# A change to a kernel

A Trainium2 kernel in Tile. Each change is traced through the code before it is run; then its result is given, and at the end why.

## The inputs

From the reference program:

~~~python
kernel_name = 'mk_gnn_preln_d2_gnn_r8_118a41'
~~~

The reference program's inputs, by name, type and shape:

~~~text
x: float32 [12500, 128]
src: int32 [200000]
dst: int32 [200000]
edge_attr_50: float32 [200000, 50]
L0_gnn_W_rel: float32 [128, 128]
L0_gnn_W_root: float32 [128, 128]
L0_gnn_b_rel: float32 [128]
L1_gnn_We1: float32 [50, 128]
L1_gnn_be1: float32 [128]
L1_gnn_We2: float32 [128, 128]
L1_gnn_be2: float32 [128]
L1_gnn_Wn1: float32 [128, 128]
L1_gnn_bn1: float32 [128]
L1_gnn_Wn2: float32 [128, 128]
L1_gnn_bn2: float32 [128]
~~~

## The kernel

This version passes the check below. Parts that the changes do not touch are left out, as marked.

~~~python
import math
from contextlib import ExitStack
import concourse.bass as bass
import concourse.tile as tile
from concourse import mybir
from concourse.bass import ds
from concourse.masks import make_identity
from concourse._compat import with_exitstack
F32 = mybir.dt.float32
I32 = mybir.dt.int32
AF = mybir.ActivationFunctionType
ALU = mybir.AluOpType
AX = mybir.AxisListType
PSUM = bass.MemoryType.PSUM
DRAM = bass.MemoryType.DRAM
P = 128
D = 128
GT = 8
GE = GT * P
W = 128
WG = 512
GL = 4
NB = 4
HB = 6
OB = 3
EG = 2
XB = 4
FB = 4
EP = 51
EPS = 1e-5
def batches_of(n_nodes):
    batches = []
    n0 = 0
    while n0 < n_nodes:
        nt = min(NB, (n_nodes - n0) // P)
        rows = P if nt else n_nodes - n0
        nt = max(nt, 1)
        batches.append((n0, rows, nt))
        n0 += rows * nt
    return batches
def last_groups(n_nodes, n_edges):
    ng = -(-n_edges // GE)
    groups = []
    for end in range(NB * P, n_nodes + NB * P, NB * P):
        share = min(end / n_nodes, 1.0)
        edges = share * n_edges + 5 * math.sqrt(n_edges * share * (1 - share)) + 16
        groups.append(min(ng - 1, -(-math.ceil(edges) // GE) - 1))
    return groups
def starts_needed(n_nodes, n_edges):
    ng = -(-n_edges // GE)
    need = [0] * ng
    for b, e in enumerate(last_groups(n_nodes, n_edges)):
        for g in range(e + 1, ng):
            need[g] = min((b + 1) * NB * P, n_nodes)
    return need
@with_exitstack
def kernel_body(
    ctx: ExitStack,
    tc: tile.TileContext,
    n_edges: int,
    x: bass.AP,
    src_t: bass.AP,
    dst_t: bass.AP,
    ef_t: bass.AP,
    need: bass.AP,
    w_rel_t: bass.AP,
    w_root_t: bass.AP,
    b_rel: bass.AP,
    we1: bass.AP,
    be1: bass.AP,
    we2: bass.AP,
    be2: bass.AP,
    wn1: bass.AP,
    bn1: bass.AP,
    wn2: bass.AP,
    bn2: bass.AP,
    out: bass.AP,
):
    nc = tc.nc
    N = x.shape[0]
    EF = we1.shape[0]
    assert EF <= EP == ef_t.shape[0]
    NT = src_t.shape[1]
    NG = NT // GT
    NW = -(-N // WG)
    assert NG <= 512 and N + W <= NW * WG
    ready = last_groups(N, n_edges)
    NBT = len(ready)
    batches = [(b * NB * P, min(NB, -(-(N - b * NB * P) // P))) for b in range(NBT)]
    FG = min(NG, NBT + FB)
    def rows_of(ap, n0, rows, nt):
        return ap[n0 : n0 + rows * nt, :].rearrange("(t p) d -> p t d", p=rows)
    def all_rows(t, rows, nt):
        return t.unsqueeze(1).to_broadcast([P, NB, D])[:rows, :nt, :]
    const = ctx.enter_context(tc.tile_pool(name="const", bufs=1))
    dram = ctx.enter_context(tc.tile_pool(name="dram", bufs=1, space=DRAM))
    def single(shape, name, dtype=F32):
        return const.tile(shape, dtype, name=name)
    h0_d = dram.tile([N, D], F32, name="h0_d")
    h1_d = dram.tile([N, D], F32, name="h1_d")
    agg = single([P, NW * WG], "agg")
    keep = single([P, -(-N // P), D], "keep")
    src_sb = single([P, NT], "src_sb", I32)
    rel = single([P, NG, GT], "rel")
    base_i = single([1, NG], "base_i", I32)
    bad_i = single([1, 1], "bad_i", I32)
    w_root_sb, w_rel_sb = single([D, D], "w_root_sb"), single([D, D], "w_rel_sb")
    we1_sb, we2_sb = single([EF, D], "we1_sb"), single([D, D], "we2_sb")
    wn1_sb, wn2_sb = single([D, D], "wn1_sb"), single([D, D], "wn2_sb")
    be1_sb, bn1_sb = single([D, 1], "be1_sb"), single([D, 1], "bn1_sb")
    be2_sb = single([P, D], "be2_sb")
    b_rel_r, bn2_r = single([1, NB, D], "b_rel_r"), single([1, NB, D], "bn2_r")
    ident, iota = single([P, P], "ident"), single([P, WG], "iota")
    eps, ones_c, ones_r = single([P, 1], "eps"), single([P, 1], "ones_c"), single([1, P], "ones_r")
    zero = single([P, 1], "zero")
    with (
        tc.tile_pool(name="fast", bufs=1) as fp,
        tc.tile_pool(name="fast_ps", bufs=1, space=PSUM) as pp,
    ):
        def many(n, shape, name, dtype=F32):
            return [fp.tile(shape, dtype, name=f"{name}{i}") for i in range(n)]
        base_f, need_f, count = (many(1, [1, NG], n)[0] for n in ("base_f", "need_f", "count"))
        inside_n, = many(1, [P, 1], "inside_n")
        total, = many(1, [1, 2], "total")
        hs = many(HB, [P, GT, D], "hs")
        oh = many(OB, [P, GT, W], "oh")
        ef = many(2, [P, EG * GE], "ef")
        dst_i = ef[1][:, :NT].bitcast(I32).rearrange("p (g t) -> p g t", t=GT)
        hid = many(2, [P, GT * P], "hid")
        st, mv = many(2, [P, NB, 6], "st"), many(2, [P, NB, 2], "mv")
        sd, rs, nm = many(2, [P, NB], "sd"), many(2, [P, NB], "rs"), many(2, [P, NB], "nm")
        stn, mvn = many(3, [P, NB, 6], "stn"), many(3, [P, NB, 2], "mvn")
        sdn, rsn, nmn = (many(3, [P, NB], n) for n in ("sdn", "rsn", "nmn"))
        xt = many(XB, [P, NB, D], "xt")
        hT = many(1, [P, NB, P], "hT")
        h0 = many(3, [P, NB, D], "h0")
        h1 = h0[:2]
        hid2 = many(1, [P, NB * P], "hid2")
        ot = xt[:3]
        assert NT <= EG * GE
        io_b, ap0, ap1, b3 = (pp.tile([P, WG], F32, name=f"bank{i}") for i in range(4))
        hp_b, wp_b = (pp.tile([P, 2 * WG], F32, name=f"pair{i}") for i in range(2))
        io, ap = io_b[:, :W], [ap0[:, :W], ap1[:, :W]]
        op = b3.rearrange("p (t d) -> p t d", d=D)
        wp = wp_b.rearrange("p (t d) -> p t d", d=D)
        tp = wp_b[:, :WG].rearrange("p (t d) -> p t d", d=P)
        rp = wp_b[:, WG:].rearrange("p (t d) -> p t d", d=D)
        b4 = hp_b[:, :WG]
        AB = len(ap)
        V, A, T, G, S = nc.vector, nc.scalar, nc.tensor, nc.gpsimd, nc.sync
        sems, counts, seen, done = {}, {}, {}, {}
        def inc(ins, sem, by=1):
            if sem not in sems:
                sems[sem], counts[sem] = tc.alloc_semaphore(f"s_{sem}"), 0
            ins.then_inc(sems[sem], by)
            counts[sem] += by
            return sem, counts[sem]
        def at(engine, *needs):
            best = {}
            for need_ in needs:
                if need_ is not None:
                    best[need_[0]] = max(best.get(need_[0], 0), need_[1])
            for sem, n in best.items():
                if n > seen.get((engine.engine, sem), 0):
                    seen[engine.engine, sem] = n
                    engine.wait_ge(sems[sem], n)
        tiles_of = [min(GT, -(-(n_edges - g * GE) // P)) for g in range(NG)]
        def fetch(layer, g):
            k = layer * NG + g
            at(G, done["src", 0 if g < 8 else 1], done.get(("ap", k - HB)))
            if layer:
                at(G, *(done["h1 out", b] for b in range(max(0, NBT - 2), NBT)))
            elif g >= FG:
                at(G, *(done["h0 out", b] for b in range(max(0, NBT - 3), NBT)))
            for t in range(tiles_of[g]):
                ins = G.indirect_dma_start(
                    out=hs[k % HB][:, t, :], out_offset=None,
                    in_=h1_d if layer else x if g < FG else h0_d,
                    in_offset=bass.IndirectOffsetOnAxis(
                        ap=src_sb[:, g * GT + t : g * GT + t + 1], axis=0
                    ),
                )
                done["hs", k] = inc(ins, f"hs{k % HB}", 16)
        def compare(layer, g):
            n = tiles_of[g]
            k = layer * NG + g
            at(V, done.get(("ap", k - OB)), done["rel"])
            return V.tensor_tensor(
                oh[k % OB][:, :n, :],
                io.unsqueeze(1).to_broadcast([P, n, W]),
                rel[:, g, :n].unsqueeze(2).to_broadcast([P, n, W]),
                ALU.is_equal,
            )
        def stats(xr, n, rows, st_, mv_, sd_, free):
            at(V, *free)
            for t in range(n):
                ins = V.bn_stats(st_[:rows, t, :], xr[:rows, t, :])
            at(V, inc(ins, "dve"))
            for t in range(n):
                ins = V.bn_aggr(mv_[:rows, t, :], st_[:rows, t, :])
            at(A, inc(ins, "dve"))
            ins = A.activation(sd_[:rows, :n], mv_[:rows, :n, 1], AF.Sqrt, bias=eps[:rows])
            return inc(ins, "act")
        def scales(n, rows, mv_, sd_, rs_, nm_, deviations):
            at(V, deviations)
            ins = V.reciprocal(rs_[:rows, :n], sd_[:rows, :n])
            at(V, inc(ins, "dve"))
            ins = V.scalar_tensor_tensor(
                nm_[:rows, :n], mv_[:rows, :n, 0], -1.0, rs_[:rows, :n], op0=ALU.mult, op1=ALU.mult
            )
            return inc(ins, "dve")
        def normalized(h, xr, n, rows, rs_, nm_):
            for t in range(n):
                ins = A.activation(
                    h[:rows, t, :], xr[:rows, t, :], AF.Relu,
                    bias=nm_[:rows, t : t + 1], scale=rs_[:rows, t : t + 1],
                )
            return inc(ins, "act")
        pending, later, clock = [], [], [0]
        def push(unit):
            clock[0] += 1
            unit[0]()
            while pending:
                pending.pop()()
            pending.append(unit[1])
            while later and later[0][0] <= clock[0]:
                later.pop(0)[1]()
        def norm(g, c):
            n = min(NB, tiles_of[g] - c * NB)
            xr = hs[g % HB][:, c * NB : (c + 1) * NB, :]
            dev = []
            def first():
                dev.append(stats(xr, n, P, st[c], mv[c], sd[c], (done["hs", g], done.get(("h", c)))))
            def second():
                at(A, scales(n, P, mv[c], sd[c], rs[c], nm[c], *dev))
                done["h", c] = done["h of", g] = normalized(xr, xr, n, P, rs[c], nm[c])
            return first, second
        def load(g):
            n = min(EG, NG - g)
            e = ef[g // EG % 2]
            at(S, done.get(("hp", g - EG - 1)), done["inside"])
            ins = S.dma_start(out=e[:EP, : n * GE], in_=ef_t[:, g * GE : (g + n) * GE])
            done["ef", g // EG] = inc(ins, f"ef{g // EG % 2}", 16)
        def hidden(g):
            n = tiles_of[g] * P
            at(T, done["ef", g // EG], done.get(("hid", g - 1)), done["const"])
            e = ef[g // EG % 2][:EF, g % EG * GE : (g % EG + 1) * GE]
            for c in range(0, n, WG):
                m = min(WG, n - c)
                ins = T.matmul(hp_b[:, c : c + m], we1_sb, e[:, c : c + m], start=True, stop=True)
            done["hp", g] = inc(ins, "pe")
            at(A, done["hp", g], done.get(("wp", g - 2)))
            ins = A.activation(hid[g % 2][:, :n], hp_b[:, :n], AF.Silu, bias=be1_sb)
            done["hid", g] = inc(ins, "act")
        def weigh(g):
            n = tiles_of[g]
            at(T, done["hid", g], done.get(("msg", g - 1)), done["keep", NBT - 1])
            for t in range(n):
                ins = T.matmul(
                    wp[:, t, :], hid[g % 2][:, t * P : (t + 1) * P], we2_sb, start=True, stop=True
                )
            done["wp", g] = inc(ins, "pe")
            compare(1, g)
            at(V, done["wp", g])
            w, h = wp[:, :n, :], hs[(NG + g) % HB][:, :n, :]
            ins = V.tensor_add(w, w, be2_sb.unsqueeze(1).to_broadcast([P, n, D]))
            at(V, inc(ins, "dve"), done["hs", NG + g])
            done["msg", g] = inc(V.tensor_mul(h, w, h), "dve")
        def scatter(layer, g):
            k = layer * NG + g
            if layer:
                at(T, done["msg", g])
            else:
                at(T, done["h of", g] if g < FG else done["hs", k], done["oh", k])
            at(T, done.get(("add", k - AB)))
            for t in range(tiles_of[g]):
                ins = T.matmul(
                    ap[k % AB], hs[k % HB][:, t, :], oh[k % OB][:, t, :],
                    start=(t == 0), stop=(t == tiles_of[g] - 1),
                )
            done["ap", k] = inc(ins, "pe")
        firsts = {}
        def add(layer, g):
            k = layer * NG + g
            if g % GL == 0:
                _, firsts[k] = nc.values_load_multi_w_load_instructions(
                    base_i[0:1, g : min(g + GL, NG)],
                    engines=[mybir.EngineType.DVE], min_val=0, max_val=N - 1,
                )
            at(V, done["ap", k], done.get(("add", k - 1)), done["agg"])
            window = agg[:, ds(firsts[k - g % GL][g % GL], W)]
            done["add", k] = inc(V.tensor_add(window, window, ap[k % AB]), "dve")
            return done["add", k]
        def node_dma(b, sb, dram_, sem, load, second=None):
            n0, nt = batches[b]
            whole = min(nt, (N - n0) // P)
            if whole:
                parts = [(S, sb[:, :whole, :], rows_of(dram_, n0, P, whole))]
            else:
                parts = []
            if whole < nt:
                left = N - n0 - whole * P
                parts.append((second or S, sb[:left, whole, :], dram_[n0 + whole * P : N, :]))
            for engine, chip, memory in parts:
                o, i = (chip, memory) if load else (memory, chip)
                last = inc(engine.dma_start(out=o, in_=i), sem, 16)
            return last
        def node_load(b):
            at(S, done.get(("kept", b - XB)))
            done["xt", b] = node_dma(b, xt[b % XB], x, f"xt{b % XB}", True)
        def node_root(b):
            n0, nt = batches[b]
            xr, h, i = xt[b % XB], h0[b % 3], b % 2
            dev = []
            def first():
                dev.append(
                    stats(xr, nt, P, stn[i], mvn[i], sdn[i], (done["xt", b], done.get(("h0", b - 2))))
                )
            def second():
                at(A, scales(nt, P, mvn[i], sdn[i], rsn[i], nmn[i], *dev))
                at(A, done.get(("h0 out", b - 3)), done.get(("tp", b - 3)))
                done["h0", b] = normalized(h, xr, nt, P, rsn[i], nmn[i])
                at(S, done["h0", b])
                done["h0 out", b] = node_dma(b, h, h0_d, f"h0out{b % 3}", False)
                at(T, done["h0", b], done.get(("hT", b - 1)), done["ident"])
                for t in range(nt):
                    ins = T.transpose(tp[:, t, :], h[:, t, :], ident)
                done["tp", b] = inc(ins, "pe")
                later.append((clock[0] + 2, lambda: node_root_b(b)))
            return first, second
        def node_root_b(b):
            n0, nt = batches[b]
            at(A, done["tp", b], done.get(("rp", b - 1)))
            done["hT", b] = inc(A.copy(hT[0][:, :nt, :], tp[:, :nt, :]), "act")
            later.append((clock[0] + 1, lambda: node_root_c(b)))
        def node_root_c(b):
            n0, nt = batches[b]
            at(T, done["hT", b], done.get(("kept", b - 1)), done["const"])
            for t in range(nt):
                ins = T.matmul(rp[:, t, :], hT[0][:, t, :], w_root_sb, start=True, stop=True)
            done["rp", b] = inc(ins, "pe")
            later.append((clock[0] + 2, lambda: node_root_d(b)))
        def node_root_d(b):
            n0, nt = batches[b]
            t0 = n0 // P
            at(V, done["rp", b])
            ins = V.tensor_add(keep[:, t0 : t0 + nt, :], rp[:, :nt, :], xt[b % XB][:, :nt, :])
            done["kept", b] = inc(ins, "dve")
            if b + XB < NBT:
                node_load(b + XB)
        def node_sum(b):
            n0, nt = batches[b]
            t0 = n0 // P
            at(T, done.get(("keep", b - 1)), done["const"], done["ones"])
            T.matmul(op[:, :nt, :], ones_r, b_rel_r[:, :nt, :], start=True, stop=False)
            at(T, done["add", ready[b]])
            for t in range(nt):
                s = n0 + t * P
                ins = T.matmul(
                    op[:, t, :], agg[:, s : s + P], w_rel_sb, start=False, stop=(t == nt - 1)
                )
            done["op", b] = inc(ins, "pe")
            at(V, done["op", b], done["kept", b])
            o = op[:, :nt, :]
            ins = V.tensor_add(o, o, keep[:, t0 : t0 + nt, :])
            done["dev", b] = stats(
                op, nt, P, stn[2], mvn[2], sdn[2], (inc(ins, "dve"), done.get(("h1", b - 1)))
            )
            ins = V.memset(agg[:, n0 : n0 + nt * P], 0.0)
            done["agg"] = inc(ins, "dve")
        def node_norm(b):
            n0, nt = batches[b]
            at(A, scales(nt, P, mvn[2], sdn[2], rsn[2], nmn[2], done["dev", b]))
            if b < 2:
                at(A, *(done["h0 out", b] for b in range(max(0, NBT - 3), NBT)))
            else:
                at(A, done["h1 out", b - 2], done["keep", b - 2])
            done["h1", b] = normalized(h1[b % 2], op, nt, P, rsn[2], nmn[2])
        def node_store(b):
            at(S, done["h1", b])
            if b == NBT - 1:
                at(A, done["h1", b])
            done["h1 out", b] = node_dma(b, h1[b % 2], h1_d, f"h1out{b % 2}", False, A)
        def node_keep(b):
            n0, nt = batches[b]
            t0 = n0 // P
            at(V, done["h1", b])
            ins = V.tensor_add(keep[:, t0 : t0 + nt, :], op[:, :nt, :], h1[b % 2][:, :nt, :])
            done["keep", b] = inc(ins, "dve")
        def node_hidden(b):
            n0, nt = batches[b]
            m = nt * P
            at(T, done["add", NG + ready[b]], done.get(("ot", b - 1)), done["keep", NBT - 1])
            ins = T.matmul(b3[:, :m], wn1_sb, agg[:, n0 : n0 + m], start=True, stop=True)
            at(A, inc(ins, "pe"), done.get(("out mm", b - 1)))
            ins = A.activation(hid2[0][:, :m], b3[:, :m], AF.Silu, bias=bn1_sb)
            done["hid2", b] = inc(ins, "act")
        def node_out(b):
            n0, nt = batches[b]
            t0 = n0 // P
            at(T, done["hid2", b])
            T.matmul(op[:, :nt, :], ones_r, bn2_r[:, :nt, :], start=True, stop=False)
            for t in range(nt):
                ins = T.matmul(
                    op[:, t, :], hid2[0][:, t * P : (t + 1) * P], wn2_sb,
                    start=False, stop=(t == nt - 1),
                )
            done["out mm", b] = inc(ins, "pe")
            at(V, done["out mm", b], done.get(("out", b - 3)))
            o = ot[b % 3][:, :nt, :]
            ins = V.tensor_add(o, op[:, :nt, :], keep[:, t0 : t0 + nt, :])
            done["ot", b] = inc(ins, "dve")
        def node_out_store(b):
            at(S, done["ot", b])
            if b == NBT - 1:
                at(A, done["ot", b])
            done["out", b] = node_dma(b, ot[b % 3], out, f"out{b % 3}", False, A)
        with tc.tile_critical():
            first = min(8, NG) * GT
            done["src", 0] = inc(S.dma_start(out=src_sb[:, :first], in_=src_t[:, :first]), "src0", 16)
            ins = S.dma_start(out=dst_i, in_=dst_t.rearrange("p (g t) -> p g t", t=GT))
            done["dst"] = inc(ins, "dst", 16)
            if first < NT:
                ins = S.dma_start(out=src_sb[:, first:], in_=src_t[:, first:])
            done["src", 1] = inc(ins, "src1", 16) if first < NT else done["src", 0]
            for b in range(min(XB, NBT)):
                node_load(b)
            done["need"] = inc(S.dma_start(out=need_f, in_=need), "need", 16)
            for t, ap_ in (
                (w_root_sb, w_root_t), (b_rel_r, b_rel.unsqueeze(1).to_broadcast([1, NB, D])),
                (w_rel_sb, w_rel_t), (we1_sb, we1), (we2_sb, we2),
                (wn1_sb, wn1), (wn2_sb, wn2), (be1_sb, be1), (bn1_sb, bn1),
                (be2_sb, be2.to_broadcast([P, D])),
                (bn2_r, bn2.unsqueeze(1).to_broadcast([1, NB, D])),
            ):
                done["const"] = inc(S.dma_start(out=t, in_=ap_), "const", 16)
            ins = G.iota(
                iota, pattern=[[1, WG]], base=0, channel_multiplier=0,
                allow_small_or_imprecise_dtypes=True,
            )
            done["iota"] = inc(ins, "pool")
# ... lines 442 to 478 left out
            def check_b():
                at(V, done["inside"])
                ins = V.tensor_scalar(total[:, 0:1], b4[0:1, :1], -1.0, float(n_edges), op0=ALU.mult, op1=ALU.add)
                at(V, inc(ins, "dve"))
                ins = V.tensor_add(total[:, 0:1], total[:, 0:1], total[:, 1:2])
                at(V, inc(ins, "dve"))
                done["checked"] = inc(V.tensor_copy(bad_i, total[:, 0:1]), "dve")
            beside = {0: {}, 1: {}}
            def plan(layer, g, what):
                beside[layer].setdefault(min(max(g, 0), NG), []).append(what)
            for layer, parts in (
                (0, (node_sum, node_norm, node_keep, node_store)),
                (1, (node_hidden, node_out, node_out_store)),
            ):
                begin = 0 if layer else FG
                for b in range(NBT):
                    begin = max(begin, ready[b] + 1)
                    for i, part in enumerate(parts):
                        plan(layer, begin + i, lambda b=b, part=part: part(b))
                    begin += len(parts) - 1
            plan(0, FG, check_a)
            plan(0, FG + 1, check_b)
            for g in range(0, min(2 * EG, NG), EG):
                plan(0, max(NG - 8, FG + 2), lambda g=g: load(g))
            for g in range(min(2, NG)):
                plan(0, max(NG - 7, FG + 2), lambda g=g: hidden(g))
            nothing = (lambda: None, lambda: None)
            for layer in range(2):
                fetch(layer, 0)
                if layer:
                    weigh(0)
                else:
                    done["oh", 0] = inc(compare(0, 0), "dve")
                for g in range(NG):
                    k = layer * NG + g
                    if g + 1 < NG:
                        fetch(layer, g + 1)
                    if not layer:
                        if g + 1 < NG:
                            compared = compare(0, g + 1)
                            if not g:
                                done["oh", 1] = inc(compared, "dve")
                        if g < FG:
                            for c in range(-(-tiles_of[g] // NB)):
                                push(norm(g, c))
                            push(node_root(g) if g < NBT else nothing)
                        if g:
                            done["oh", k + 1] = add(0, g - 1)
                        scatter(0, g)
                    else:
                        if g:
                            add(1, g - 1)
                        if 2 * EG <= g + 3 < NG and (g + 3) % EG == 0:
                            load(g + 3)
                        if g + 2 < NG:
                            hidden(g + 2)
                        scatter(1, g)
                        if g + 1 < NG:
                            weigh(g + 1)
                    for what in beside[layer].get(g, ()):
                        what()
                add(layer, NG - 1)
                for what in beside[layer].get(NG, ()):
                    what()
            G.drain()
            for b in range(max(0, NBT - 3), NBT):
                at(S, done["out", b])
    with (
        tc.tile_pool(name="slow", bufs=1) as sp,
        tc.tile_pool(name="slow_ps", bufs=1, space=PSUM) as pp,
    ):
        def norm_relu(xt, rows, nt):
            st = sp.tile([P, NB, 6], F32, name="st")
            mv = sp.tile([P, NB, 2], F32, name="mv")
            for t in range(nt):
                nc.vector.bn_stats(st[:rows, t, :], xt[:rows, t, :])
                nc.vector.bn_aggr(mv[:rows, t, :], st[:rows, t, :])
            sd = sp.tile([P, NB], F32, name="sd")
            nc.scalar.activation(sd[:rows, :nt], mv[:rows, :nt, 1], AF.Sqrt, bias=eps[:rows])
            rs = sp.tile([P, NB], F32, name="rs")
            nc.vector.reciprocal(rs[:rows, :nt], sd[:rows, :nt])
            nm = sp.tile([P, NB], F32, name="nm")
# ... lines 561 to 563 left out
            h = sp.tile([P, NB, D], F32, name="h")
# ... lines 565 to 570 left out
        def all_edges(h_d, weighted):
            nc.vector.memset(agg, 0.0)
            with tc.For_i(0, NG, 1) as g:
                idx = sp.tile([P, GT], I32, name="idx")
                nc.sync.dma_start(out=idx, in_=src_t[:, ds(g * GT, GT)])
                to_i = sp.tile([P, GT], I32, name="to_i")
                nc.sync.dma_start(out=to_i, in_=dst_t[:, ds(g * GT, GT)])
                to = sp.tile([P, GT], F32, name="to")
                nc.vector.tensor_copy(to, to_i)
                hs = sp.tile([P, GT, D], F32, name="hs")
# ... lines 581 to 585 left out
                if weighted:
                    ef = sp.tile([EF, GE], F32, name="ef")
                    nc.sync.dma_start(out=ef, in_=ef_t[:EF, ds(g * GE, GE)])
                    for c in range(0, GT, NB):
                        hp = pp.tile([P, NB * P], F32, name="hp")
# ... lines 591 to 593 left out
                        hid = sp.tile([P, NB * P], F32, name="hid")
                        nc.scalar.activation(hid, hp, AF.Silu, bias=be1_sb)
                        wp = pp.tile([P, NB, D], F32, name="wp")
# ... lines 597 to 601 left out
                        msg = sp.tile([P, NB, D], F32, name="msg")
                        nc.vector.tensor_add(msg, wp, all_rows(be2_sb, P, NB))
                        nc.vector.tensor_mul(hs[:, c : c + NB, :], msg, hs[:, c : c + NB, :])
                for w in range(NW):
                    off = sp.tile([P, GT], F32, name="off")
                    nc.vector.tensor_scalar_add(off, to, float(-w * WG))
                    oh = sp.tile([P, GT, WG], F32, name="oh")
# ... lines 609 to 614 left out
                    ap = pp.tile([P, WG], F32, name="ap")
# ... lines 616 to 622 left out
        with tc.If(bad > 0):
            for n0, rows, nt in batches_of(N):
                xt = sp.tile([P, NB, D], F32, name="xt")
# ... lines 626 to 628 left out
                tp = pp.tile([P, NB, P], F32, name="tp")
                for t in range(nt):
                    nc.tensor.transpose(tp[:, t, :rows], h[:rows, t, :], ident[:rows, :rows])
                hT = sp.tile([P, NB, P], F32, name="hT")
                nc.scalar.copy(hT[:, :nt, :rows], tp[:, :nt, :rows])
                rp = pp.tile([P, NB, D], F32, name="rp")
# ... lines 635 to 645 left out
            for n0, rows, nt in batches_of(N):
                op = pp.tile([P, NB, D], F32, name="op")
# ... lines 648 to 658 left out
            for n0, rows, nt in batches_of(N):
                m = rows * nt
                hp = pp.tile([P, NB * P], F32, name="hp")
                nc.tensor.matmul(hp[:, :m], wn1_sb, agg[:, n0 : n0 + m], start=True, stop=True)
                hid = sp.tile([P, NB * P], F32, name="hid")
                nc.scalar.activation(hid[:, :m], hp[:, :m], AF.Silu, bias=bn1_sb)
                op = pp.tile([P, NB, D], F32, name="op")
# ... lines 666 to 673 left out
                ot = sp.tile([P, NB, D], F32, name="ot")
                nc.vector.tensor_add(
                    ot[:rows, :nt, :], op[:rows, :nt, :], keep[:rows, n0 // P : n0 // P + nt, :]
                )
                nc.sync.dma_start(out=rows_of(out, n0, rows, nt), in_=ot[:rows, :nt, :])
def kernel(**inputs):
    import numpy as np
    import concourse.bacc as bacc
    from concourse.bass_utils import run_bass_kernel_spmd
    a = {k: np.asarray(v) for k, v in inputs.items()}
    n_edges = a["src"].shape[0]
    pad = -n_edges % GE
    def by_tile(v, fill):
        return np.pad(v, (0, pad), constant_values=fill).reshape(-1, P).T
    arrays = {
        "x": a["x"],
        "src_t": by_tile(a["src"], 0),
        "dst_t": by_tile(a["dst"], -1),
        "ef_t": np.pad(a["edge_attr_50"].T, ((0, EP - a["edge_attr_50"].shape[1]), (0, pad))),
        "need": np.array([starts_needed(a["x"].shape[0], n_edges)], np.float32),
        "w_rel_t": a["L0_gnn_W_rel"].T,
        "w_root_t": a["L0_gnn_W_root"].T,
        "b_rel": a["L0_gnn_b_rel"].reshape(1, -1),
        "we1": a["L1_gnn_We1"],
# ... lines 698 to 707 left out
    args = [
        nc.dram_tensor(k, v.shape, mybir.dt.from_np(v.dtype), kind="ExternalInput").ap()
        for k, v in arrays.items()
    ]
    args.append(nc.dram_tensor("out_x", a["x"].shape, F32, kind="ExternalOutput").ap())
# ... lines 713 to 717 left out
~~~

## The check

Each version is built for the chip and then run in the instruction-level simulator with its race detector on. The run must end, and the outputs must be finite and agree with the reference within bounds. A version can fail by a data race, a semaphore race, a deadlock, NaN or inf, wrong values, a read of memory that it has not written, or a refusal by the build. The simulator fills memory that was never written with NaN and refuses most reads of bytes that still belong to an earlier tile. Tile gives a tile its slot at its first write; tiles of one tag take their slots in the order in which the code first writes them, while other ready work may be reordered; a deadlock over slots is found when the kernel is built.

## Change 1, to the kernel above

~~~diff
--- before.py
+++ after.py
@@ -27,6 +27,9 @@
 XB = 4
 FB = 4
 EP = 51
+HELP = (2, 3)
+HC = (72, 64)
+HL = 16
 EPS = 1e-5
 def batches_of(n_nodes):
     batches = []
@@ -46,6 +49,13 @@
         edges = share * n_edges + 5 * math.sqrt(n_edges * share * (1 - share)) + 16
         groups.append(min(ng - 1, -(-math.ceil(edges) // GE) - 1))
     return groups
+def helped(n_nodes, n_edges):
+    ng = n_edges // GE
+    nbt = len(last_groups(n_nodes, n_edges))
+    return [
+        list(range(begin + 5 + step, ng - 1, step))
+        for begin, step in ((min(ng, nbt + FB), HELP[0]), (nbt + 1, HELP[1]))
+    ]
 def starts_needed(n_nodes, n_edges):
     ng = -(-n_edges // GE)
     need = [0] * ng
@@ -63,6 +73,7 @@
     dst_t: bass.AP,
     ef_t: bass.AP,
     need: bass.AP,
+    help_t: bass.AP,
     w_rel_t: bass.AP,
     w_root_t: bass.AP,
     b_rel: bass.AP,
@@ -88,6 +99,7 @@
     NBT = len(ready)
     batches = [(b * NB * P, min(NB, -(-(N - b * NB * P) // P))) for b in range(NBT)]
     FG = min(NG, NBT + FB)
+    helps = [(layer, h) for layer, groups in enumerate(helped(N, n_edges)) for h in groups]
     def rows_of(ap, n0, rows, nt):
         return ap[n0 : n0 + rows * nt, :].rearrange("(t p) d -> p t d", p=rows)
     def all_rows(t, rows, nt):
@@ -98,8 +110,10 @@
         return const.tile(shape, dtype, name=name)
     h0_d = dram.tile([N, D], F32, name="h0_d")
     h1_d = dram.tile([N, D], F32, name="h1_d")
+    keep_d = dram.tile([N, D], F32, name="keep_d")
     agg = single([P, NW * WG], "agg")
-    keep = single([P, -(-N // P), D], "keep")
+    table = single([P, -(-N // P) * P], "table")
+    keep = table.rearrange("p (t d) -> p t d", d=D)
     src_sb = single([P, NT], "src_sb", I32)
     rel = single([P, NG, GT], "rel")
     base_i = single([1, NG], "base_i", I32)
@@ -132,19 +146,18 @@
         stn, mvn = many(3, [P, NB, 6], "stn"), many(3, [P, NB, 2], "mvn")
         sdn, rsn, nmn = (many(3, [P, NB], n) for n in ("sdn", "rsn", "nmn"))
         xt = many(XB, [P, NB, D], "xt")
-        hT = many(1, [P, NB, P], "hT")
+        hc = many(2, [P, P], "hc")
+        help_i, = many(1, list(help_t.shape), "help_i", I32)
         h0 = many(3, [P, NB, D], "h0")
         h1 = h0[:2]
         hid2 = many(1, [P, NB * P], "hid2")
-        ot = xt[:3]
         assert NT <= EG * GE
         io_b, ap0, ap1, b3 = (pp.tile([P, WG], F32, name=f"bank{i}") for i in range(4))
         hp_b, wp_b = (pp.tile([P, 2 * WG], F32, name=f"pair{i}") for i in range(2))
         io, ap = io_b[:, :W], [ap0[:, :W], ap1[:, :W]]
         op = b3.rearrange("p (t d) -> p t d", d=D)
         wp = wp_b.rearrange("p (t d) -> p t d", d=D)
-        tp = wp_b[:, :WG].rearrange("p (t d) -> p t d", d=P)
-        rp = wp_b[:, WG:].rearrange("p (t d) -> p t d", d=D)
+        tp = [wp_b[:, c : c + WG].rearrange("p (t d) -> p t d", d=P) for c in (0, WG)]
         b4 = hp_b[:, :WG]
         AB = len(ap)
         V, A, T, G, S = nc.vector, nc.scalar, nc.tensor, nc.gpsimd, nc.sync
@@ -172,7 +185,7 @@
                 at(G, *(done["h1 out", b] for b in range(max(0, NBT - 2), NBT)))
             elif g >= FG:
                 at(G, *(done["h0 out", b] for b in range(max(0, NBT - 3), NBT)))
-            for t in range(tiles_of[g]):
+            for t in range(tiles_of[g] - ((layer, g) in helps)):
                 ins = G.indirect_dma_start(
                     out=hs[k % HB][:, t, :], out_offset=None,
                     in_=h1_d if layer else x if g < FG else h0_d,
@@ -255,6 +268,8 @@
         def weigh(g):
             n = tiles_of[g]
             at(T, done["hid", g], done.get(("msg", g - 1)), done["keep", NBT - 1])
+            if not g:
+                at(T, *(done.get(("hx", k)) for k in range(NG)))
             for t in range(n):
                 ins = T.matmul(
                     wp[:, t, :], hid[g % 2][:, t * P : (t + 1) * P], we2_sb, start=True, stop=True
@@ -264,14 +279,14 @@
             at(V, done["wp", g])
             w, h = wp[:, :n, :], hs[(NG + g) % HB][:, :n, :]
             ins = V.tensor_add(w, w, be2_sb.unsqueeze(1).to_broadcast([P, n, D]))
-            at(V, inc(ins, "dve"), done["hs", NG + g])
+            at(V, inc(ins, "dve"), done["hs", NG + g], done.get(("hx", NG + g)))
             done["msg", g] = inc(V.tensor_mul(h, w, h), "dve")
         def scatter(layer, g):
             k = layer * NG + g
             if layer:
                 at(T, done["msg", g])
             else:
-                at(T, done["h of", g] if g < FG else done["hs", k], done["oh", k])
+                at(T, done["h of", g] if g < FG else done["hs", k], done["oh", k], done.get(("hx", k)))
             at(T, done.get(("add", k - AB)))
             for t in range(tiles_of[g]):
                 ins = T.matmul(
@@ -286,6 +301,7 @@
                 _, firsts[k] = nc.values_load_multi_w_load_instructions(
                     base_i[0:1, g : min(g + GL, NG)],
                     engines=[mybir.EngineType.DVE], min_val=0, max_val=N - 1,
+                    skip_runtime_bounds_check_because="targets are nodes",
                 )
             at(V, done["ap", k], done.get(("add", k - 1)), done["agg"])
             window = agg[:, ds(firsts[k - g % GL][g % GL], W)]
@@ -305,10 +321,10 @@
                 o, i = (chip, memory) if load else (memory, chip)
                 last = inc(engine.dma_start(out=o, in_=i), sem, 16)
             return last
-        def node_load(b):
-            at(S, done.get(("kept", b - XB)))
-            done["xt", b] = node_dma(b, xt[b % XB], x, f"xt{b % XB}", True)
-        def node_root(b):
+        def node_load(b, dram_=x):
+            at(S, done.get(("xt free", b % XB)))
+            done["xt", b] = node_dma(b, xt[b % XB], dram_, f"xt{b % XB}", True)
+        def node_first(b):
             n0, nt = batches[b]
             xr, h, i = xt[b % XB], h0[b % 3], b % 2
             dev = []
@@ -318,51 +334,40 @@
                 )
             def second():
                 at(A, scales(nt, P, mvn[i], sdn[i], rsn[i], nmn[i], *dev))
-                at(A, done.get(("h0 out", b - 3)), done.get(("tp", b - 3)))
-                done["h0", b] = normalized(h, xr, nt, P, rsn[i], nmn[i])
+                at(A, done.get(("h0 out", b - 3)), done.get(("turned", b - 3)))
+                done["h0", b] = done["xt free", b % XB] = normalized(h, xr, nt, P, rsn[i], nmn[i])
                 at(S, done["h0", b])
                 done["h0 out", b] = node_dma(b, h, h0_d, f"h0out{b % 3}", False)
-                at(T, done["h0", b], done.get(("hT", b - 1)), done["ident"])
+                if b + XB < NBT:
+                    node_load(b + XB)
+                at(T, done["h0", b], done.get(("table", b - 2)), done["ident"])
                 for t in range(nt):
-                    ins = T.transpose(tp[:, t, :], h[:, t, :], ident)
-                done["tp", b] = inc(ins, "pe")
-                later.append((clock[0] + 2, lambda: node_root_b(b)))
+                    ins = T.transpose(tp[i][:, t, :], h[:, t, :], ident)
+                done["turned", b] = inc(ins, "pe")
+                later.append((clock[0] + 2, lambda: node_table(b, tp[i])))
             return first, second
-        def node_root_b(b):
-            n0, nt = batches[b]
-            at(A, done["tp", b], done.get(("rp", b - 1)))
-            done["hT", b] = inc(A.copy(hT[0][:, :nt, :], tp[:, :nt, :]), "act")
-            later.append((clock[0] + 1, lambda: node_root_c(b)))
-        def node_root_c(b):
-            n0, nt = batches[b]
-            at(T, done["hT", b], done.get(("kept", b - 1)), done["const"])
-            for t in range(nt):
-                ins = T.matmul(rp[:, t, :], hT[0][:, t, :], w_root_sb, start=True, stop=True)
-            done["rp", b] = inc(ins, "pe")
-            later.append((clock[0] + 2, lambda: node_root_d(b)))
-        def node_root_d(b):
-            n0, nt = batches[b]
-            t0 = n0 // P
-            at(V, done["rp", b])
-            ins = V.tensor_add(keep[:, t0 : t0 + nt, :], rp[:, :nt, :], xt[b % XB][:, :nt, :])
-            done["kept", b] = inc(ins, "dve")
-            if b + XB < NBT:
-                node_load(b + XB)
+        def node_table(b, turned):
+            n0, nt = batches[b]
+            m = nt * P
+            at(A, done["turned", b])
+            ins = A.copy(table[:, n0 : n0 + m], turned.rearrange("p t d -> p (t d)")[:, :m])
+            done["table", b] = inc(ins, "act")
         def node_sum(b):
             n0, nt = batches[b]
-            t0 = n0 // P
-            at(T, done.get(("keep", b - 1)), done["const"], done["ones"])
+            at(T, done.get(("keep", b - 1)), done["const"], done["ones"], done["table", b])
             T.matmul(op[:, :nt, :], ones_r, b_rel_r[:, :nt, :], start=True, stop=False)
-            at(T, done["add", ready[b]])
-            for t in range(nt):
-                s = n0 + t * P
-                ins = T.matmul(
-                    op[:, t, :], agg[:, s : s + P], w_rel_sb, start=False, stop=(t == nt - 1)
-                )
+            for layer_agg, w_sb in ((table, w_root_sb), (agg, w_rel_sb)):
+                for t in range(nt):
+                    s = n0 + t * P
+                    ins = T.matmul(
+                        op[:, t, :], layer_agg[:, s : s + P], w_sb,
+                        start=False, stop=(layer_agg is agg and t == nt - 1),
+                    )
+                at(T, done["add", ready[b]])
             done["op", b] = inc(ins, "pe")
-            at(V, done["op", b], done["kept", b])
+            at(V, done["op", b], done["xt", b])
             o = op[:, :nt, :]
-            ins = V.tensor_add(o, o, keep[:, t0 : t0 + nt, :])
+            ins = V.tensor_add(o, o, xt[b % XB][:, :nt, :])
             done["dev", b] = stats(
                 op, nt, P, stn[2], mvn[2], sdn[2], (inc(ins, "dve"), done.get(("h1", b - 1)))
             )
@@ -376,29 +381,49 @@
             else:
                 at(A, done["h1 out", b - 2], done["keep", b - 2])
             done["h1", b] = normalized(h1[b % 2], op, nt, P, rsn[2], nmn[2])
+        def node_keep(b):
+            n0, nt = batches[b]
+            at(V, done["h1", b])
+            ins = V.tensor_add(xt[b % XB][:, :nt, :], op[:, :nt, :], h1[b % 2][:, :nt, :])
+            done["keep", b] = done["b3"] = inc(ins, "dve")
         def node_store(b):
             at(S, done["h1", b])
             if b == NBT - 1:
                 at(A, done["h1", b])
             done["h1 out", b] = node_dma(b, h1[b % 2], h1_d, f"h1out{b % 2}", False, A)
-        def node_keep(b):
-            n0, nt = batches[b]
-            t0 = n0 // P
-            at(V, done["h1", b])
-            ins = V.tensor_add(keep[:, t0 : t0 + nt, :], op[:, :nt, :], h1[b % 2][:, :nt, :])
-            done["keep", b] = inc(ins, "dve")
+            at(S, done["keep", b])
+            kept = node_dma(b, xt[b % XB], keep_d, f"kept{b % XB}", False)
+            done["kept", b] = done["xt free", b % XB] = kept
+            if b + XB < NBT:
+                node_load(b + XB)
+        def node_again(b):
+            i = b % 3
+            at(S, done["h1 out", b], done.get(("turned again", b - 3)))
+            if b < 3:
+                at(S, *(done["h1 out", c] for c in range(max(0, NBT - 2), NBT)))
+            done["h1 in", b] = node_dma(b, h0[i], h1_d, f"h1in{i}", True)
+        def node_turn(b):
+            n0, nt = batches[b]
+            at(T, done["h1 in", b], done["b3"])
+            for t in range(nt):
+                ins = T.transpose(op[:, t, :], h0[b % 3][:, t, :], ident)
+            done["turned", b] = done["turned again", b] = inc(ins, "pe")
+            at(A, done["op", NBT - 1], *done.get("columns", ()))
+            node_table(b, op)
+            done["b3"] = done["table", b]
         def node_hidden(b):
             n0, nt = batches[b]
             m = nt * P
-            at(T, done["add", NG + ready[b]], done.get(("ot", b - 1)), done["keep", NBT - 1])
+            at(T, done["add", NG + ready[b]], done["b3"], done["keep", NBT - 1])
             ins = T.matmul(b3[:, :m], wn1_sb, agg[:, n0 : n0 + m], start=True, stop=True)
             at(A, inc(ins, "pe"), done.get(("out mm", b - 1)))
             ins = A.activation(hid2[0][:, :m], b3[:, :m], AF.Silu, bias=bn1_sb)
-            done["hid2", b] = inc(ins, "act")
+            done["hid2", b] = done["b3"] = inc(ins, "act")
+            if b + 2 < NBT:
+                node_load(b + 2, keep_d)
         def node_out(b):
             n0, nt = batches[b]
-            t0 = n0 // P
-            at(T, done["hid2", b])
+            at(T, done["hid2", b], done["b3"])
             T.matmul(op[:, :nt, :], ones_r, bn2_r[:, :nt, :], start=True, stop=False)
             for t in range(nt):
                 ins = T.matmul(
@@ -406,15 +431,54 @@
                     start=False, stop=(t == nt - 1),
                 )
             done["out mm", b] = inc(ins, "pe")
-            at(V, done["out mm", b], done.get(("out", b - 3)))
-            o = ot[b % 3][:, :nt, :]
-            ins = V.tensor_add(o, op[:, :nt, :], keep[:, t0 : t0 + nt, :])
-            done["ot", b] = inc(ins, "dve")
+            at(V, done["out mm", b], done["xt", b])
+            o = xt[b % XB][:, :nt, :]
+            ins = V.tensor_add(o, op[:, :nt, :], o)
+            done["ot", b] = done["b3"] = inc(ins, "dve")
         def node_out_store(b):
             at(S, done["ot", b])
             if b == NBT - 1:
                 at(A, done["ot", b])
-            done["out", b] = node_dma(b, ot[b % 3], out, f"out{b % 3}", False, A)
+            out_done = node_dma(b, xt[b % XB], out, f"out{b % XB}", False, A)
+            done["out", b] = done["xt free", b % XB] = out_done
+        def copies(i, lo, hi, engine, kind):
+            for c in range(lo, hi, HL):
+                n = min(HL, hi - c)
+                at(engine, done["help"])
+                _, nodes = nc.values_load_multi_w_load_instructions(
+                    help_i[i % P : i % P + 1, i // P, c : c + n], engines=[kind],
+                    min_val=0, max_val=N - 1, skip_runtime_bounds_check_because="sources are nodes",
+                )
+                at(engine, done.get(("tile", i - 2)), *(done["table", b] for b in range(NBT)))
+                for j in range(n):
+                    to, column = hc[i % 2][:, c + j : c + j + 1], table[:, ds(nodes[j], 1)]
+                    if engine is V:
+                        ins = V.tensor_add(to, column, io[:, 0:1])
+                    else:
+                        ins = A.copy(to, column)
+            return inc(ins, "dve" if engine is V else "act")
+        def spread(i, layer, part):
+            step, cut = HELP[layer], HC[layer]
+            for engine, kind, first, last in (
+                (V, mybir.EngineType.DVE, 0, cut), (A, mybir.EngineType.Activation, cut, P)
+            ):
+                lo, hi = (first + (last - first) * (part + j) // step // 8 * 8 for j in (0, 1))
+                if part + 1 == step:
+                    hi = last
+                done["columns", engine is V] = copies(i, lo, hi, engine, kind)
+            done["columns"] = done["columns", True], done["columns", False]
+        def turn(i, layer):
+            bank = b3[:, :P] if layer else tp[i % 2][:, 0, :]
+            at(T, *done["columns"])
+            at(T, done["b3"] if layer else done.get(("placed", i - 2)), done["table", NBT - 1])
+            done["tile", i] = inc(T.transpose(bank, hc[i % 2], ident), "pe")
+        def place(i, layer, h):
+            bank = b3[:, :P] if layer else tp[i % 2][:, 0, :]
+            k = layer * NG + h
+            at(A, done["tile", i], done.get(("ap", k - HB)))
+            done["hx", k] = done["placed", i] = inc(A.copy(hs[k % HB][:, GT - 1, :], bank), "act")
+            if layer:
+                done["b3"] = done["placed", i]
         with tc.tile_critical():
             first = min(8, NG) * GT
             done["src", 0] = inc(S.dma_start(out=src_sb[:, :first], in_=src_t[:, :first]), "src0", 16)
@@ -426,6 +490,7 @@
             for b in range(min(XB, NBT)):
                 node_load(b)
             done["need"] = inc(S.dma_start(out=need_f, in_=need), "need", 16)
+            done["help"] = inc(S.dma_start(out=help_i, in_=help_t), "help", 16)
             for t, ap_ in (
                 (w_root_sb, w_root_t), (b_rel_r, b_rel.unsqueeze(1).to_broadcast([1, NB, D])),
                 (w_rel_sb, w_rel_t), (we1_sb, we1), (we2_sb, we2),
@@ -496,6 +561,19 @@
                     for i, part in enumerate(parts):
                         plan(layer, begin + i, lambda b=b, part=part: part(b))
                     begin += len(parts) - 1
+            for b in range(min(XB, NBT)):
+                plan(0, NBT + 1, lambda b=b: node_load(b))
+            for b in range(NBT):
+                plan(1, b - 1, lambda b=b: node_again(b))
+                plan(1, b, lambda b=b: node_turn(b))
+            for b in range(min(2, NBT)):
+                plan(1, ready[0] - 1, lambda b=b: node_load(b, keep_d))
+            for i, (layer, h) in enumerate(helps):
+                step = HELP[layer]
+                for part in range(step):
+                    plan(layer, h - 4 - step + part, lambda *a, i=i, layer=layer, part=part: spread(i, layer, part))
+                plan(layer, h - 4, lambda i=i, layer=layer: turn(i, layer))
+                plan(layer, h - (4 if layer else 2), lambda i=i, layer=layer, h=h: place(i, layer, h))
             plan(0, FG, check_a)
             plan(0, FG + 1, check_b)
             for g in range(0, min(2 * EG, NG), EG):
@@ -521,7 +599,7 @@
                         if g < FG:
                             for c in range(-(-tiles_of[g] // NB)):
                                 push(norm(g, c))
-                            push(node_root(g) if g < NBT else nothing)
+                            push(node_first(g) if g < NBT else nothing)
                         if g:
                             done["oh", k + 1] = add(0, g - 1)
                         scatter(0, g)
@@ -541,7 +619,7 @@
                 for what in beside[layer].get(NG, ()):
                     what()
             G.drain()
-            for b in range(max(0, NBT - 3), NBT):
+            for b in range(max(0, NBT - XB), NBT):
                 at(S, done["out", b])
     with (
         tc.tile_pool(name="slow", bufs=1) as sp,
@@ -685,12 +763,17 @@
     pad = -n_edges % GE
     def by_tile(v, fill):
         return np.pad(v, (0, pad), constant_values=fill).reshape(-1, P).T
+    helps = [h for groups in helped(a["x"].shape[0], n_edges) for h in groups]
+    help_t = np.zeros((P, -(-max(len(helps), 1) // P), P), np.int32)
+    for i, h in enumerate(helps):
+        help_t[i % P, i // P] = a["src"][(h + 1) * GE - P : (h + 1) * GE]
     arrays = {
         "x": a["x"],
         "src_t": by_tile(a["src"], 0),
         "dst_t": by_tile(a["dst"], -1),
         "ef_t": np.pad(a["edge_attr_50"].T, ((0, EP - a["edge_attr_50"].shape[1]), (0, pad))),
         "need": np.array([starts_needed(a["x"].shape[0], n_edges)], np.float32),
+        "help_t": help_t,
         "w_rel_t": a["L0_gnn_W_rel"].T,
         "w_root_t": a["L0_gnn_W_root"].T,
         "b_rel": a["L0_gnn_b_rel"].reshape(1, -1),
~~~

### Trace

1. Hunks in order.
- Constants `HELP`, `HC`, `HL`, and `helped()`, which lists groups whose last tile is built on chip.
- New input `help_t`; list `helps`.
- New DRAM `keep_d`. `keep` becomes a view of the new SBUF `table`.
- `hT` leaves, `hc` (2 x [P,P]) and `help_i` arrive, `ot` leaves. `tp` becomes two views, one per bank of `wp_b`; `rp` leaves.
- `fetch` gathers one tile less for helped groups.
- `weigh` and `scatter` gain waits on `hx`. `add` skips the runtime bounds check.
- `node_load` takes a source and waits on "xt free".
- `node_root*` becomes `node_first` and `node_table`.
- `node_sum` accumulates table@w_root and agg@w_rel in bank `b3`, and adds `xt`.
- `node_keep` writes `xt`, and `node_store` spills it to `keep_d`.
- New `node_again` and `node_turn`. `node_hidden` and `node_out` use a `done["b3"]` chain, and output goes through `xt`.
- New `copies`, `spread`, `turn`, `place`, with their plans; final waits on XB outputs; host-side `help_t`.

2. Space. `table` has the byte count of the old `keep`: ceil(N/P)*128*4 bytes per partition. `hT` freed 2048 B; `hc` takes 1024 B. `help_i` takes 512 B per 128 helps. PSUM tiles are unchanged. No growth for up to 256 helps.

3. First layer transposes. `tp[0]` and `tp[1]` are columns 0-511 and 512-1023 of `wp_b`, one 2 KiB bank each. Batch 0 uses tp[0], batch 1 tp[1], batch 2 tp[0] after `done.get(("table", b - 2))`. The closure binds its own `i`. `h0[b % 3]` is rewritten after `h0 out` and `turned` of b-3. Does the reload of `xt` outrun its readers? `done["xt free", b % XB]` is the ScalarE normalize, which waits on VectorE `scales`, after `stats`. It closes.

4. The reload of x. `plan(0, NBT + 1, ... node_load(b))` runs at g=NBT+1. `node_first(NBT-1)` is pushed at g=NBT-1, its second half at the next push, g=NBT or earlier. So "xt free" holds each slot's final reader. `node_sum(0)` is planned no sooner than FG=NBT+4. `node_sum` fetches `done["xt", b]` at call time, so it gets the reload count. Batch 4 is loaded in `node_store(0)`, planned before `node_sum(4)`.

5. `node_sum`. Its first matmul has start=True over `op[:, :nt, :]`; all others add in the same bank, and no other b3 user is issued between them. `at(T, ..., done["table", b])` orders the table read. The `at(T, done["add", ready[b]])` after the table loop stands before the agg matmuls. The VectorE addition has one PSUM input and one SBUF input; legal. The `agg` memset still follows `done["op", b]` through VectorE.

6. Spill. `node_store` waits `done["keep", b]`, writes `keep_d`, and `node_load(b+XB)` waits `kept`. keep is planned at begin+2 and store at begin+3, and store(b) is appended ahead of sum(b+1) at the same g. Could a layer-1 load of `keep_d` precede its write? Batches with b+XB<NBT had their kept count waited on by S. The last four are the current "xt free" of the four slots, waited on by the layer-1 loads of b=0..3, all before any load of those last rows. The full count means data landed, per the Trainium skill's DMA page. It closes.

7. Layer-1 reload of h1. `node_again(0)` writes h0[0], which is h1[0]. Readers were the h1 stores, waited on for the last two batches when b<3, and `node_keep` on VectorE, whose `keep` S waited on in every `node_store`. h0[2] was read by the h0 stores and the transposes; ScalarE waited on those before the h1 work that the stores follow. b=3 waits `turned again` 0, planned at g=0 against g=2. The `h1_d` rows themselves are covered by `done["h1 out", b]` plus the last two.

8. Overwriting `table`. Readers of the old contents are `node_sum` matmuls and layer-0 column copies. `at(A, done["op", NBT - 1], *done.get("columns", ()))` covers both; "columns" holds the last VectorE and ScalarE counts. Layer-1 copies start at NBT+9-7=NBT+2, while `node_turn(NBT-1)` is at NBT-1. They then wait every `table` count.

9. Bank b3 in layer 1. With turns up to g=NBT-1 and `node_hidden(0)` at ready[0]+1, the users mix. Sequence possible: `node_hidden(b)` sets b3 to the Silu; `node_turn` waits it, transposes, and b3 becomes the copy; `node_out(b)` waits `hid2` and b3, ending at `ot`. A helper's `turn` does not set b3, but `place` with the same i is appended right after it at the same g=h-4, and does. Nothing slips between. The clobbered value of `done["hid2"]` in the bank is harmless, since `hid2` is in SBUF.

10. Column copies. Layer 0: VectorE parts [0,32),[32,72); ScalarE [72,96),[96,128). Layer 1: VectorE [0,16),[16,40),[40,64); ScalarE [64,80),[80,104),[104,128). All 128 columns are written and no part is empty, so `ins` exists. `io[:, 0:1]` is the first iota value, compared against `rel`; the copy into io is in left-out lines, with base=0 iota printed, so zero is added. Only one PSUM operand; the bank io_b has no printed user besides VectorE.
`hc[i % 2]` waits `tile` i-2. For layer 0, spread(i+2) starts at h-2 and turn(i) was at h-4. Is `done["columns"]` overwritten before turn(i)? At g=h-4 the list has turn(i) before spread(i+1, 0), as i is the outer loop. Layer 1, step 3, gives the same order.

11. Register loads. `help_i[i % P : i % P + 1, i // P, c : c + n]` reads one partition, up to 16 values; VectorE also keeps 4 from `add`. Whether such a load accepts an arbitrary partition, and how many registers there are, the Trainium skill does not say. Twenty live values plus address arithmetic looks moderate; it is a residual build risk. `ds(nodes[j], 1)` is along the free dimension.

12. Placement. `place` waits `done["ap", k-HB]`: scatter of h-6, issued before g=h-4 or h-2. The gather fills tiles 0..6 only, `place` tile 7: disjoint. Layer 0: `scatter` waits `hx`. Layer 1: `weigh` waits `hx` before the in-place multiply, and scatter follows msg. The transpose banks wait `placed` i-2, and `weigh(0)` waits all layer-0 `hx` before touching `wp_b`. `helped` stops below ng-1 with ng = n_edges//GE, so tile 7 is full. `src[(h+1)*GE-P:(h+1)*GE]` is tile 7 under `by_tile`. hc is [feature, edge]; its transpose is [edge, feature]. Correct values.

13. Outputs. `node_hidden(b)` loads batch b+2; from b=2 on its slot's last user is `out` b-2, stored already. `node_out` adds in place in xt; the store waits `ot`. The end waits the last XB outputs. Partial-tile rows not loaded hold older finite data when NBT>XB.

14. Deadlock. S waits in node_store, node_again and node_load all name work issued earlier, such as keep, turned again, out. T's `turn` waits on columns issued at h-5 or earlier; V and A there wait only on tables and `tile` i-2. No cycle.

15. Weighing. No fault found. The riskiest access is the layer-1 rewrite of `table`, closed by `at(A, done["op", NBT - 1], *done.get("columns", ()))`. What remains is the register load of step 11 and the left-out lines, which might name removed views. Forecast: it passes.

Verdict before the run: it passes the check (chance of passing: 77 in 100).

### Result

The version passed the check. It also gave the right result on a Trainium2 chip.

## Why change 1 passed

A near version failed with a data race:

~~~text
PsumBankConflict: PSUM bank conflict (core 0): Activation READ(bank3_149) and the earlier DVE READ(bank3_149) both use PSUM bank 3, partitions 0-31, and nothing orders them: the earlier instruction is DVE instruction #7533 and engine Activation is only synchronized with DVE instructions through #7512.
Prior Instruction I-45864 : DVE TensorTensor wait:S[s_xt3]>=208 out=[dt.float32@xt3_138_set:[[512, 128], [1, 512]]] in=[dt.float32@bank3_149_set:[[512, 128], [1, 512]], dt.float32@xt3_138_set:[[512, 128], [1, 512]]] op=AluOpType.add  update:S[s_dve]++1
[cut]
~~~

From that version to this one:

~~~diff
--- before.py
+++ after.py
@@ -574,5 +574,5 @@
                     plan(layer, h - 4 - step + part, lambda *a, i=i, layer=layer, part=part: spread(i, layer, part))
                 plan(layer, h - 4, lambda i=i, layer=layer: turn(i, layer))
-                plan(layer, h - 2, lambda i=i, layer=layer, h=h: place(i, layer, h))
+                plan(layer, h - (4 if layer else 2), lambda i=i, layer=layer, h=h: place(i, layer, h))
             plan(0, FG, check_a)
             plan(0, FG + 1, check_b)
~~~

The weakest point is bank 3 in layer 1. `turn` transposes into `b3[:, :P]` after waiting on `done["b3"]`, but it does not advance that entry. Only `place` does, with `done["b3"] = done["placed", i]`. Any bank user issued between them would not wait for the transposed tile.

Here `h - (4 if layer else 2)` plans a layer-1 `place` at the same g as its `turn`, appended directly after it, so nothing is issued between. The next user waits on ScalarE's copy.

The near version planned `place` at `h - 2`. The message names a VectorE add with `xt3` as output and `bank3` and `xt3` as inputs, waiting on `s_xt3`. That matches `V.tensor_add(o, op[:, :nt, :], o)` in `node_out`. The ScalarE read is likely the copy in `place`: it waits on `done["tile", i]`, counted before that add, so nothing covers VectorE #7533. `node_out` would also overwrite the tile before it is copied (values not run).

The rule on two engines in one bank is in the message and in the Trainium skill's PSUM page, reads against reads included. Layer 0 may keep `h - 2` because its helper tiles use `tp[i % 2]`, guarded by `placed` i-2.

The trace in hindsight. The forecast was right. Step 9 decided it: `turn` leaves `done["b3"]` alone and `place` at the same g sets it, so "Nothing slips between". The near version's race is what follows once that spacing is two groups.

Step 14 is false in "V and A there wait only on tables and `tile` i-2": `copies` also has `at(engine, done["help"])`, a load issued at the start, so no cycle arises.

The splits in step 10 and the plan offsets in steps 8 and 10 recount correctly. Step 10 rested on left-out lines for the contents of `io`, and step 13 assumed finite data in unloaded rows. The pass settles step 11's doubt about the register loads and step 15's about removed views, for this build.

To carry over. When several chains share one PSUM bank through a single "last user" entry, check that each writer that does not update the entry is followed, in issue order, by its reader that does, with no other bank user between them.
